# A change to a kernel

A Trainium2 kernel in raw Bass. Each change is traced through the code before it is run; then its result is given, and at the end why.

## The inputs

From the reference program:

~~~python
kernel_name = 'mk_flamingo_gated_d2_seqx_r4_61b352'
~~~

The reference program's inputs, by name, type and shape:

~~~text
x: float32 [4, 512, 512]
ctx_1024: float32 [4, 512, 256]
g_xattn: float32 [2]
g_ffn: float32 [2]
L0_xattn_Wq: float32 [128, 256]
L0_xattn_bq: float32 [128]
L0_xattn_Wk: float32 [128, 256]
L0_xattn_bk: float32 [128]
L0_ffn_pweight: float32 [512, 512, 4]
L0_ffn_nweight: float32 [512, 512, 4]
L0_ffn_exps: float32 [4]
L0_ffn_bexps: float32 [4]
L0_ffn_mask_weight: float32 [4]
L0_ffn_scale: float32 [1]
L0_ffn_pbias: float32 [512, 4]
L0_ffn_nbias: float32 [512, 4]
L0_ffn_biasscale: float32 [1]
L1_xattn_Wq: float32 [512, 2048]
L1_xattn_Wk: float32 [256, 2048]
L1_xattn_Wv: float32 [256, 2048]
L1_xattn_Wo: float32 [2048, 512]
L1_xattn_gq: float32 [128]
L1_xattn_gk: float32 [128]
L1_ffn_topk_idx: int32 [2, 256, 4]
L1_ffn_topk_weight: float32 [2, 256, 4]
L1_ffn_gate_weight: float32 [16, 352, 512]
L1_ffn_up_weight: float32 [16, 352, 512]
L1_ffn_down_weight: float32 [16, 512, 352]
~~~

## The kernel

This version passes the check below. Parts that the changes do not touch are left out, as marked.

~~~python
from contextlib import ExitStack
import concourse.bass as bass
from concourse import mybir
F32 = mybir.dt.float32
F32R = mybir.dt.float32r
I32 = mybir.dt.int32
ALU = mybir.AluOpType
ACT = mybir.ActivationFunctionType
AX_X = mybir.AxisListType.X
P = 128
B, S, D, C = 4, 512, 512, 256
NT = S // P
DT = D // P
CT = C // P
H, HD = 16, 128
NBITS = 4
E, I, TOPK = 16, 352, 4
PAIRS = NT * TOPK
NB = (NT * P * TOPK + E * (P - 1)) // P
NBW = 32
IT = -(-I // P)
HALF = I // 2
GU = 2 * DT * HALF
DN = IT * D
HW = IT * P
ITEMS = [(h, 0) for h in range(H)] + [(h, b) for h in range(H) for b in range(1, B)]
NI = len(ITEMS)
T0 = H + 4
# ... lines 29 to 37 left out
L0_ORDER = stages("""
    Q0 R0 S0 T0 Q1 P0 S1 C0 C1 T1 C2 C3 P1 Q2 C4 C5 S2 C6 T2 C7 Q3 P2 D0 C8 C9 S3 C10 T3 C11 P3 D1 C12 C13 C14 C15
    E0 E1 E2 E3 D2 E4 E5 E6 E7 D3 E8 E9 F1 E10 E11 F0 E12 E13 F2 E14 E15 X0 x0 F3 X1""")
ACT_ORDER = stages("""
    K0 K1 K2 Q0 G0 R0 K3 S0 T0 A0 Q1 A1 P0 A2 A3 S1 K4 A4 A5 G1 T1 P1 K5 A6 Q2 A7 G2 d0 A8 G3 S2 A9 G4 W0 G5 A10 T2
    G6 G7 P2 Q3 A11 A12 A13 G8 W1 d1 G9 G10 S3 D0 G11 T3 G12 W2 P3 G13 A14 G14 G15 A15 W3 D1 d2 D2 d3 D3 f1 F1 f0 F0
    H0 f2 F2 X0 f3 x0 F3 z0 X1""")
DVE_ORDER = stages("""
    Y0 K0 K1 K2 Z0 Q0 R0 S0 G0 T0 m0 Q1 P0 S1 m1 C0 C1 T1 C2 C3 P1 G1 Q2 m2 G2 S2 C4 G3 C5 T2 G4 C6 G5 C7 G6 P2 G7
# ... lines 47 to 65 left out
MOMENTS, NMOMENTS = numbered("mCE", DVE_ORDER)
SHIFT = {key: n for n, key in enumerate(key for key in POOL_ORDER if key[0] in "CE")}
NORMS = [key for key in ACT_ORDER if key[0] in "df"]
LAST_TURN = {this: TURN[last[0].upper(), last[1]] for last, this in zip(NORMS, NORMS[1:])}
WIDE, _ = numbered("CE", L0_ORDER)
# ... lines 71 to 80 stand in the diff
LAST = {b: max(t for t in range(NI) if ITEMS[t][1] == b) for b in range(B)}
def flamingo_kernel(nc, x, xT, ctxT, vecs, w0, bits, w1, w_gu, w_dn, topk_idx, topk_w, x0_dram, rows_dram, y_dram, out):
    x_tiles = x.rearrange("(b i p) d -> b p i d", b=B, p=P)
    out_tiles = out.rearrange("(b i p) d -> b p i d", b=B, p=P)
    with ExitStack() as ctx:
        def sb(name, shape, dt=F32):
            return ctx.enter_context(nc.sbuf_tensor(name, shape, dt))
        def sem(name):
            return ctx.enter_context(nc.semaphore(name))
        def hi_lo(name, shape):
            return [sb(f"{name}_{part}", shape, F32R) for part in ("hi", "lo")]
        def f32(ap):
            return ap.bitcast(F32)
# ... lines 94 to 96 left out
        with nc.sbuf_tensor("xnT_raw", [P, 2, B * DT * S], F32) as xnT_raw:
            pass
        xnT = hi_lo("xnT", [P, B, DT, S])
        with nc.sbuf_tensor("cT_raw", [P, 2, B * CT * S], F32) as cT_raw:
            pass
        with nc.sbuf_tensor("cT_round", [P, 2, B * CT * S], F32R) as cT_round:
            pass
        cT = hi_lo("cT", [P, B, CT, S])
        probT = hi_lo("probT", [P, NT, S])
        kv = hi_lo("kv", [P, 2, 2, S])
        qT = hi_lo("qT", [P, 2, S])
        oT = hi_lo("oT", [P, S])
# ... lines 109 to 113 left out
        sqs = hi_lo("sqs", [P, S])
        prob = sb("prob", [P, NT, S])
# ... lines 116 to 136 left out
        neg_max = sb("neg_max", [P, 2, NT])
        neg_bias = sb("neg_bias", [P, 2, NT])
        row_sum = sb("row_sum", [P, 2, NT])
        inv_sum = sb("inv_sum", [P, 2, NT])
# ... lines 141 to 152 left out
        def squares(t):
            return (prob if t == 0 else xn)[:, 0, :]
        def key_scratch(t):
            return (prob if t == 0 else xn)[:, 1, :].rearrange("p (i c) -> p i c", i=NT)
# ... lines 157 to 159 left out
        w0s = oT
# ... lines 161 to 164 left out
        before = wo[1][:, PAIRS * E:PAIRS * E + P]
        every = wo[1][:, PAIRS * E + P:PAIRS * E + 2 * P]
        block_of = prob[:, 3, :].rearrange("p (c b) -> p c b", c=PAIRS)
# ... lines 168 to 171 left out
        place = [t[:].rearrange("p (c q) -> p c q", c=NT) for t in (oT[0], oT[1], wo[0], wo[1])]
# ... lines 173 to 177 left out
            return cT[part][:, 0, n - 1, :] if n <= CT else cT[part][:, n - 2, :, :]
        wf = [t[:, :, :, :].rearrange("p a b c -> p (a b) c") for t in kv]
        s_bank = [ctx.enter_context(nc.psum_tensor(f"s_bank{i}", [P, 512], F32)) for i in range(2)]
        t_bank = [ctx.enter_context(nc.psum_tensor(f"t_bank{i}", [P, 512], F32)) for i in range(2)]
        w_bank = [ctx.enter_context(nc.psum_tensor(f"w_bank{i}", [P, 512], F32)) for i in range(2)]
# ... lines 183 to 188 stand in the diff
        x_in = [sem(f"x_in{b}") for b in range(B)]
        xT_in = [sem(f"xT_in{b}") for b in range(B)]
        split_in = [sem(f"split_in{i}") for i in range(2 + B)]
        planes_in = [sem(f"planes_in{i}") for i in range(4)]
        wq_in, wkv_in, wo_in = sem("wq_in"), sem("wkv_in"), sem("wo_in")
# ... lines 194 to 213 left out
        kv_mm, kv_first, kv_second, k_squares, k_scaled, v_hi, v_lo = (
            sem("kv_mm"), sem("kv_first"), sem("kv_second"), sem("k_squares"), sem("k_scaled"), sem("v_hi"), sem("v_lo"))
        kT_mm, kT_hi, kT_lo = sem("kT_mm"), sem("kT_hi"), sem("kT_lo")
        q_mm, q_hi, q_lo, q_squared, sq_lo, q_ss_mm, q_ss_own, q_ss_out, q_scale_ready = (
            sem("q_mm"), sem("q_hi"), sem("q_lo"), sem("q_squared"), sem("sq_lo"), sem("q_ss_mm"), sem("q_ss_own"),
            sem("q_ss_out"), sem("q_scale_ready"))
        s_mm, s_max, p_exp, p_turned, p_hi, p_lo = (
            sem("s_mm"), sem("s_max"), sem("p_exp"), sem("p_turned"), sem("p_hi"), sem("p_lo"))
        pv_mm, o_hi, o_lo, w_mm, w_added = sem("pv_mm"), sem("o_hi"), sem("o_lo"), sem("w_mm"), sem("w_added")
        k_own, own_max, own_inv = sem("k_own"), sem("own_max"), sem("own_inv")
# ... lines 224 to 236 left out
        def need(eng, s, per, t, c):
            wait(eng, s, per * t + c)
# ... lines 239 to 259 left out
        def _(sp):
# ... lines 261 to 295 left out
            def store(b):
                sp.wait_ge(w_added, 4 * (LAST[b] + 1))
# ... lines 298 to 300 left out
            def gate_up_weights(b, half, e):
# ... lines 302 to 308 left out
                sp.dma_start(chunk(c, GU, chunk_raw),
                             w_gu[bass.ds(e, 1), half, :, :].rearrange("a p (u s) -> p (a u) s", u=2)).then_inc(arrived, 16)
# ... lines 311 to 321 left out
            for t in range(NI + 2):
# ... lines 323 to 332 left out
                if t == LAST[0] + 2:
                    sp.wait_ge(w_added, 4 * (LAST[0] + 1))
                    sp.dma_start(x0_dram.rearrange("(i p) d -> p i d", p=P), x_sb[:, 0, :, :]).then_inc(x0_out, 16)
                if t == T0 - 1:
# ... lines 337 to 341 left out
                    sp.wait_ge(q_mm, LAST[0] + 1)
# ... lines 343 to 353 left out
                if b == NB + 1:
                    sp.wait_ge(b_hi, NB)
                    sp.wait_ge(rows_mm, NB)
# ... lines 357 to 363 left out
            for i in range(NT):
                sp.wait_ge(w_added, 4 * LAST[3] + i + 1)
# ... lines 366 to 368 left out
        def _(pe):
            def product(dst, left, right, first=True, last=True):
                (lh, ll), (rh, rl) = left, right
                pe.matmul(dst, lh, rl, start=first, stop=False)
                pe.matmul(dst, lh, rh, start=False, stop=False)
                return pe.matmul(dst, ll, rh, start=False, stop=last)
            def turn(n, tile, ready, count):
# ... lines 376 to 379 left out
                for j in range(4):
                    last = pe.transpose(turn_bank(n)[:, j * P:(j + 1) * P], tile[:, j * P:(j + 1) * P], ident[:])
                last.then_inc(turned, 1)
            pe.wait_ge(ident_ready, 2)
            def turn_keys(t):
                need(pe, k_scaled, 1, t, 1)
                if t:
                    need(pe, p_lo, 4, t - 1, 2)
                for j in range(NT):
                    last = pe.transpose(t_bank[0][:, j * P:(j + 1) * P], kv_raw[:, j, 0:HD], ident[:])
                last.then_inc(kT_mm, 1)
            def step(t):
                u, w, b = t - 1, t - 2, t - T0
                proj, score, value = t < NI, 0 <= u < NI, w >= 0
                up, down = 0 <= b < NB, 0 < b <= NB
                packed = up or down
                def key_turn():
                    if 0 < t < NI:
                        turn_keys(t)
                def scores(i):
                    if not score:
                        return
# ... lines 402 to 409 stand in the diff
                        return
# ... lines 411 to 420 stand in the diff
                    if not value:
                        return
                    need(pe, p_lo, 4, w, 4)
                    need(pe, v_lo, 1, w, 1)
                    need(pe, kv_second, 1, min(u, NI - 1), 1)
                    for j in range(NT):
# ... lines 427 to 443 stand in the diff
                        return
                    if half == 0:
                        pe.wait_ge(wkv_lo, SET[t] + 1)
                        need(pe, q_lo, 1, u, 1)
                        need(pe, q_squared, 2, u, 2)
                    else:
                        need(pe, kv_second, 1, u, 1)
                        if value:
                            need(pe, o_lo, 1, w, 1)
                    for a in range(2):
                        t0 = (2 * half + a) * P
                        for cj in range(CT):
                            last = product(j_bank[1 - half][:, a * 2 * HD:(a + 1) * 2 * HD],
                                           [c[:, ITEMS[t][1], cj, t0:t0 + P] for c in cT],
                                           [c[:, cj, :] for c in wkv], cj == 0, cj == CT - 1)
                    last.then_inc(kv_mm, 1)
                def query(tiles):
# ... lines 461 to 465 left out
                    for dj in tiles:
                        last = product(j_bank[1][:], [a[:, dj * HD:(dj + 1) * HD] for a in wq],
                                       [a[:, ITEMS[t][1], dj, :] for a in xnT], dj == 0, dj == DT - 1)
                    if DT - 1 in tiles:
                        last.then_inc(q_mm, 1)
                def query_squares():
                    if not score:
                        return
                    need(pe, sq_lo, 1, u, 1)
                    need(pe, kT_lo, 1, u, 1)
                    every_row = ones[:, 0:1].to_broadcast([P, P])
                    pe.matmul(t_bank[0][:], every_row, sqs[0][:], start=True, stop=False)
                    pe.matmul(t_bank[0][:], every_row, sqs[1][:], start=False, stop=True).then_inc(q_ss_mm, 1)
                def ranks():
# ... lines 480 to 483 left out
                    for c in range(PAIRS - 1):
                        last = pe.matmul(
# ... lines 486 to 488 left out
                    last.then_inc(ranks_mm, 1)
                    pe.matmul(w_bank[1][:, 0:PAIRS * E], every, oh, start=True, stop=True).then_inc(ranks_mm, 1)
                def table():
                    pe.wait_ge(place_ready, 1 + NT)
                    for c in range(PAIRS):
                        last = pe.matmul(w_bank[1][:, 0:NBW], place[c // TOPK][:, c % TOPK, :],
                                         token_in[:, c, :], start=c == 0, stop=c == PAIRS - 1)
                    last.then_inc(table_mm, 1)
                def turn_rows():
# ... lines 498 to 503 left out
                    for j in range(DT):
                        last = pe.transpose(w_bank[1][:, j * P:(j + 1) * P], row_raw[:, j * P:(j + 1) * P], ident[:])
                    last.then_inc(rows_mm, 1)
                def gate_up(half):
# ... lines 508 to 519 left out
                    for dj in range(DT):
                        at = dj % 2 * 2 * HALF
                        last = product(w_bank[1][:, 0:2 * HALF], [a[:, dj * P:(dj + 1) * P] for a in rowT],
                                       [a[:, dj // 2, at:at + 2 * HALF] for a in parts], dj == 0, dj == DT - 1)
                    last.then_inc(done, 1)
                def turn_inner():
# ... lines 526 to 529 left out
                    for j in range(IT):
                        last = pe.transpose(w_bank[1][:, j * P:(j + 1) * P], h_row[:, j * P:(j + 1) * P], ident[:])
                    last.then_inc(h_turned, 1)
                def project_down():
# ... lines 534 to 538 left out
                    need(pe, w_added, 4, w, 0)
                    hi, lo = chunk(c, DN, chunk_hi), chunk(c, DN, chunk_lo)
                    edge = DN // 2 - D
                    pieces = [(0, 0, 0, D), (1, 0, D, edge), (1, edge, 0, D - edge), (2, 0, D - edge, D)]
                    for j in range(IT):
                        here = [a[:, j * P:(j + 1) * P] for a in hT]
                        for n, (of, to, at, width) in enumerate(pieces):
                            if of == j:
                                half = n // 2
# ... lines 548 to 553 stand in the diff
                    query_squares()
                turn_rows()
                project_down()
                if packed:
                    query_squares()
                values()
                key_value(0)
                gate_up(0)
                probs(0)
                scores(2)
# ... lines 564 to 566 left out
                project_out(0)
                scores(3)
                probs(1)
                query((0, 1))
                if packed:
                    project_out(1)
                probs(2)
                gate_up(1)
                if packed:
                    key_turn()
                    project_out(2)
                query((2, 3))
                if packed:
                    turn_inner()
                    probs(3)
                    project_out(3)
                else:
                    project_out(1)
# ... lines 585 to 591 left out
            for kind, b in L0_ORDER:
# ... lines 593 to 600 left out
                elif kind == "Q":
# ... lines 602 to 604 left out
                    for cj, n in ((0, 0), (0, 1), (1, 0), (1, 1)) if b == 0 else ((0, 0), (1, 0), (0, 1), (1, 1)):
# ... lines 606 to 608 left out
                        last = product(s_bank[n][:], [t[:, at:at + P] for t in w0s],
                                       [t[:, b, cj, :] for t in cT], cj == 0, cj == CT - 1)
                        if cj == CT - 1:
                            last.then_inc(qk0_mm, 1)
                elif kind in "ST":
                    pe.wait_ge(qk0_lo, 2 * (b + 1))
                    for i in HALVES[kind]:
                        if b and i >= 2:
                            pe.wait_ge(e0_exp, PROB["S", b] + i - 1)
                        product(energy_bank(b, i)[:], [t[:, 0, i * P:(i + 1) * P] for t in qT],
                                [t[:, 1, :] for t in qT]).then_inc(e0_mm, 1)
                elif kind in "CE":
# ... lines 621 to 628 left out
                    for j in range(DT):
                        last = product(w_bank[n % 2][:], [t[:, b, j, i * P:(i + 1) * P] for t in xnT],
                                       [t[:, j, :] for t in right], j == 0, j == DT - 1)
                    last.then_inc(wide_mm, 1)
# ... lines 633 to 640 left out
        def _(act):
            def copy_hi(dst, src):
                return nc.scalar.copy(dst, src)
            def turned_tile(kind, b, i, n):
                act.wait_ge(turned, n + 1)
                dst = probT[0][:, :, i * P:(i + 1) * P] if kind == "P" else xnT[0][:, b, :, i * P:(i + 1) * P]
                copy_hi(dst, turn_bank(n)[:].rearrange("p (j q) -> p j q", j=4)).then_inc(turned_hi, 1)
# ... lines 648 to 651 left out
            def split_wkv(t):
                act.wait_ge(wkv_in, 16 * (SET[t] + 1))
                need(act, kv_mm, 2, t - 1, 2)
                copy_hi(wkv[0][:, :, :].rearrange("p a c -> p (a c)"), stage[:, 0, :]).then_inc(wkv_hi, 1)
            def split_wq(t):
                act.wait_ge(wq_in, 16 * (SET[t] + 1))
                need(act, q_mm, 1, t - 1, 1)
                copy_hi(wq[0][:], stage[:, 1, :]).then_inc(wq_hi, 1)
            def split_wo(t):
                act.wait_ge(wo_in, 16 * (SET[t] + 1))
                need(act, w_mm, 4, t - 1, 4)
                if t == 0:
                    act.wait_ge(table_mm, 1)
                copy_hi(wo[0][:], stage[:, 2, :]).then_inc(wo_hi, 1)
            def step(t):
                u, w, b = t - 1, t - 2, t - T0
                proj, score, value = t < NI, 0 <= u < NI, w >= 0
                up, down = 0 <= b < NB, 0 < b <= NB
                packed = up or down
                def softmax(i):
                    if not score:
# ... lines 673 to 679 stand in the diff
                    if not score:
# ... lines 681 to 693 stand in the diff
                    need(act, kv_mm, 2, t, 1)
                    need(act, kT_mm, 1, u, 1)
                    need(act, v_lo, 1, u, 1)
                    nc.scalar.copy(kv_raw[:, 0:2, :],
                                   j_bank[1][:].rearrange("p (a c) -> p a c", a=2)).then_inc(kv_first, 1)
                def second_rows():
# ... lines 700 to 702 left out
                    nc.scalar.copy(kv_raw[:, 2:4, :],
                                   j_bank[0][:].rearrange("p (a c) -> p a c", a=2)).then_inc(kv_second, 1)
                def values_rows():
# ... lines 706 to 708 left out
                    need(act, pv_mm, 1, w, 1)
                    copy_hi(kv[0][:, t % 2, 1, :].rearrange("p (j c) -> p j c", j=NT),
# ... lines 711 to 720 left out
                def query_hi():
# ... lines 722 to 725 left out
                    copy_hi(qT[0][:, t % 2, :], j_bank[1][:]).then_inc(q_hi, 1)
# ... lines 727 to 732 left out
                def query_squares():
                    if not proj:
                        return
                    need(act, q_lo, 1, t, 1)
                    need(act, q_ss_mm, 1, u, 1)
                    nc.scalar.activation(sqs[0][:], j_bank[1][:], ACT.Square).then_inc(q_squared, 1)
                    need(act, q_ss_out, 1, u, 1)
                    nc.scalar.activation(squares(t), j_bank[1][:], ACT.Square).then_inc(q_squared, 1)
                def gate_up_hi(half):
# ... lines 742 to 752 left out
                    copy_hi(chunk(c, GU, chunk_hi), chunk(c, GU, chunk_raw)).then_inc(done, 1)
                def down_hi():
# ... lines 755 to 757 left out
                    copy_hi(chunk(3 * b + 2, DN, chunk_hi), chunk(3 * b + 2, DN, chunk_raw)).then_inc(d_hi, 1)
                def rows_to_hi():
# ... lines 760 to 762 left out
                    act.wait_ge(q_mm, LAST[0] + 1)
                    wait(act, b_mm, b)
                    copy_hi(rowT[0], w_bank[1][:]).then_inc(rows_hi, 1)
                def gate_tanh(half):
                    if not up:
                        return
                    if half == 0:
# ... lines 770 to 773 left out
                    nc.scalar.activation(h_row[:, half * HALF:(half + 1) * HALF], w_bank[1][:, 0:HALF],
                                         ACT.Tanh, scale=0.5).then_inc(tanh_ready, 1)
                def inner_hi():
# ... lines 777 to 780 left out
                    copy_hi(hT[0], w_bank[1][:, 0:HW]).then_inc(h_hi, 1)
                def key_parts():
                    first_rows()
                    second_rows()
                    key_squares()
                def key_query_parts():
                    query_hi()
# ... lines 788 to 793 stand in the diff
                rows_to_hi()
                if packed:
                    if fresh(w):
                        split_wo(w)
                    if fresh(t):
                        split_wq(t)
                    values_hi()
                    softmax(0)
                    softmax(1)
                    first_rows()
                    gate_tanh(0)
                    probs_hi(0)
                    gate_up_hi(1)
                    softmax(2)
                    key_squares()
                    values_rows()
                    softmax(3)
                else:
                    softmax(0)
                    values_hi()
                    softmax(1)
# ... lines 815 to 819 left out
                    probs_hi(0)
                    second_rows()
                    key_squares()
                    softmax(2)
                    softmax(3)
                probs_hi(1)
# ... lines 826 to 838 left out
            for kind, b in ACT_ORDER:
# ... lines 840 to 842 left out
                if kind == "K":
                    act.wait_ge(split_in[b], 16)
                    copy_hi(split_part(0, b), split_stage[b]).then_inc(split_hi, 1)
                elif kind == "A":
                    of, i = divmod(b, NT)
                    act.wait_ge(xT_in[of], 16)
                    copy_hi(xnT[0][:, of, :, i * P:(i + 1) * P], raw_columns(of)[:, :, i * P:(i + 1) * P]).then_inc(
# ... lines 850 to 859 left out
                elif kind in "ST":
                    def scaled(i):
                        act.wait_ge(e0_inv, PROB["S", b] + i + 1)
                        nc.scalar.mul(prob[:, i, :], prob[:, i, :], inv_sum[:, b % 2, i:i + 1]).then_inc(e0_scaled, 1)
# ... lines 864 to 890 left out
                elif kind == "W":
                    act.wait_ge(bit_added, NBITS * (b + 1))
                    copy_hi(wf[0][:, b, :], bit_acc).then_inc(wf_hi, 1)
# ... lines 894 to 914 left out
        def _(dve):
# ... lines 916 to 920 left out
            def lower(dst, src, hi):
                return nc.vector.tensor_tensor(dst, src, hi, ALU.subtract)
# ... lines 923 to 933 left out
            def turned_tile(kind, b, i, n):
# ... lines 935 to 937 left out
                lower(where[1], turn_bank(n)[:].rearrange("p (j q) -> p j q", j=4), f32(where[0])).then_inc(
# ... lines 939 to 944 left out
            def bit_weights():
                dve.wait_ge(gates_tanh, 1)
                dve.wait_ge(mask_tanh, 1)
                then_wait(nc.vector.tensor_scalar(small[:, 4:8], small[:, 0:4], 0.5, 0.5, ALU.mult, ALU.add))
# ... lines 949 to 952 left out
            def bias_columns():
# ... lines 954 to 965 left out
                then_wait(nc.vector.tensor_scalar(bias, bias, ROUND, None, ALU.add))
                then_wait(nc.vector.tensor_scalar(bias, bias, -ROUND, 1.0 / steps, ALU.add, ALU.mult))
# ... lines 968 to 982 left out
            def slots():
# ... lines 984 to 991 left out
                then_wait(nc.vector.tensor_reduce(blocks, scratch, AX_X, ALU.add))
# ... lines 993 to 995 left out
                then_wait(nc.vector.tensor_reduce(first, scratch, AX_X, ALU.add))
# ... lines 997 to 1000 left out
                then_wait(nc.vector.tensor_reduce(slot_f, scratch, AX_X, ALU.add))
            def places():
                then_wait(nc.vector.tensor_scalar(block_f, slot_f, 0.5 / P - 0.5, None, ALU.add))
                then_wait(nc.vector.tensor_scalar(block_f, block_f, ROUND, None, ALU.add))
                then_wait(nc.vector.tensor_scalar(block_f, block_f, -ROUND, None, ALU.add))
# ... lines 1006 to 1010 left out
            def block_experts():
                then_wait(nc.vector.tensor_tensor(ends, first, blocks, ALU.add))
                then_wait(nc.vector.tensor_tensor(ended, column[:, 0:NBW].unsqueeze(2).to_broadcast([P, NBW, E]),
                                                  ends.unsqueeze(1).to_broadcast([P, NBW, E]), ALU.is_ge))
                then_wait(nc.vector.tensor_reduce(block_e, ended, AX_X, ALU.add))
# ... lines 1016 to 1020 left out
            def spot(i):
                c = slice(TOPK * i, TOPK * (i + 1))
# ... lines 1023 to 1026 left out
            def tokens():
                dve.wait_ge(table_mm, 1)
                nc.vector.tensor_copy(slot_token[:], w_bank[1][:, 0:NBW]).then_inc(table_ready, 1)
            def step(t):
                u, w, b = t - 1, t - 2, t - T0
                proj, score, value = t < NI, 0 <= u < NI, w >= 0
                up, down = 0 <= b < NB, 0 < b <= NB
                packed = up or down
                combine = b - NB - 3
                def maximum(i):
# ... lines 1037 to 1043 stand in the diff
                        return
                    need(dve, q_ss_mm, 1, u, 1)
                    own = squares(u).rearrange("p (i q) -> p i q", i=NT)
                    nc.vector.scalar_tensor_tensor(
                        out=own, in0=t_bank[0][:].rearrange("p (i q) -> p i q", i=NT), scalar=HD * EPS,
                        in1=ident[:].unsqueeze(1).to_broadcast([P, NT, P]), op0=ALU.add, op1=ALU.mult).then_inc(
                            q_ss_own, 1)
                    need(dve, q_ss_own, 1, u, 1)
                    nc.vector.tensor_reduce(q_ss[:, u % 2, :], own, AX_X, ALU.add).then_inc(q_ss_out, 1)
                def shift(i):
                    if not score:
                        return
                    if i == 0:
                        need(dve, q_scale_ready, 1, u, 1)
                    need(dve, own_max, 4, u, i + 1)
                    nc.vector.tensor_scalar(neg_bias[:, u % 2, i:i + 1], neg_max[:, u % 2, i:i + 1],
                                            q_scale[:, u % 2, i:i + 1], None, ALU.mult).then_inc(s_max, 1)
                def inverses():
                    if not value:
                        return
                    nc.vector.reciprocal(inv_sum[:, w % 2, :], row_sum[:, w % 2, :]).then_inc(own_inv, 1)
                    need(dve, own_inv, 2, w, 1)
                    nc.vector.tensor_scalar(inv_sum[:, w % 2, :], inv_sum[:, w % 2, :], tanh_g[:, 1:2], None,
                                            ALU.mult).then_inc(own_inv, 1)
                def values_lo():
                    if not value:
# ... lines 1070 to 1081 stand in the diff
                    need(dve, kv_first, 1, t, 1)
                    need(dve, kv_second, 1, t, 1)
                    need(dve, pv_mm, 1, w, 1)
                    nc.vector.tensor_copy(kv[0][:, t % 2, 1, :].rearrange("p (j c) -> p j c", j=NT),
                                          kv_raw[:, :, HD:2 * HD]).then_inc(v_hi, 1)
                def second_rows():
# ... lines 1088 to 1091 left out
                    need(dve, v_lo, 1, u, 1)
                    nc.vector.tensor_copy(kv_raw[:, 2:4, :],
                                          j_bank[0][:].rearrange("p (a c) -> p a c", a=2)).then_inc(kv_second, 1)
                def add_of(w, i):
                    if w < 0:
                        return
                    need(dve, w_mm, 4, w, i + 1)
                    if i == 0:
# ... lines 1100 to 1106 stand in the diff
                def add_before(i):
                    add_of(w - 1, i)
                def query_lo():
                    if not proj:
                        return
                    need(dve, q_hi, 1, t, 1)
                    lower(qT[1][:, t % 2, :], j_bank[1][:], f32(qT[0][:, t % 2, :])).then_inc(q_lo, 1)
                def key_lo():
# ... lines 1115 to 1117 left out
                    nc.vector.scalar_tensor_tensor(
                        out=kv[1][:, t % 2, 0, :], in0=t_bank[0][:], scalar=gain[:], in1=f32(kv[0][:, t % 2, 0, :]),
                        op0=ALU.mult, op1=ALU.subtract).then_inc(kT_lo, 1)
                def gate_up_lo():
# ... lines 1122 to 1124 left out
                    lower(chunk(3 * b, GU, chunk_lo), chunk(3 * b, GU, chunk_raw),
                          f32(chunk(3 * b, GU, chunk_hi))).then_inc(a_lo, 1)
                def copy_y():
# ... lines 1128 to 1131 left out
                    nc.vector.tensor_copy(y_row, w_bank[0][:]).then_inc(y_copied, 1)
                def rows_to_lo():
# ... lines 1134 to 1136 left out
                    lower(rowT[1], w_bank[1][:], f32(rowT[0])).then_inc(rows_lo, 1)
                def inner(half):
                    if not up:
                        return
                    dve.wait_ge(tanh_ready, 2 * b + half + 1)
                    here = h_row[:, half * HALF:(half + 1) * HALF]
                    nc.vector.scalar_tensor_tensor(out=here, in0=here, scalar=1.0, in1=w_bank[1][:, 0:HALF],
                                                   op0=ALU.add, op1=ALU.mult).then_inc(gate_ready, 1)
                    dve.wait_ge(gate_ready, 2 * b + half + 1)
                    nc.vector.tensor_tensor(here, w_bank[1][:, HALF:2 * HALF], here, ALU.mult).then_inc(h_ready, 1)
                def inner_lo():
# ... lines 1148 to 1150 left out
                    lower(hT[1], w_bank[1][:, 0:HW], f32(hT[0])).then_inc(h_lo, 1)
                def take(k):
# ... lines 1153 to 1156 left out
                        dve.wait_ge(x0_back, 16)
                    if k == 0:
                        dve.wait_ge(y_back[combine], 16 * TOPK)
                    else:
                        dve.wait_ge(y_added, n)
# ... lines 1162 to 1167 stand in the diff
                    gate_up_lo()
                    rows_to_lo()
                    copy_y()
                    squares_out()
                    inverses()
                    values_lo()
                    shift(0)
                    shift(1)
                else:
                    squares_out()
                    maximum(0)
                    maximum(1)
                    shift(0)
                    shift(1)
                    inverses()
# ... lines 1183 to 1192 left out
                if t == T0 - 2:
                    dve.wait_ge(w_added, 4 * (LAST[0] + 1))
                    batch_moments(0, NMOMENTS)
                if t == T0 - 1:
                    dve.wait_ge(x0_out, 16)
                    dve.wait_ge(rstd_ready, NMOMENTS // NT + 1)
                    for i in range(NT):
                        here = x_sb[:, 0, i, :]
# ... lines 1201 to 1209 left out
                if packed:
# ... lines 1211 to 1213 left out
                    shift(2)
                    second_rows()
                    add(0)
                    maximum(3)
                    shift(3)
                    probs_lo(1)
                    add(1)
                    probs_lo(2)
                    inner(1)
                    key_lo()
                    add(2)
                    query_lo()
                    inner_lo()
                    add(3)
                    probs_lo(3)
                else:
                    probs_lo(0)
                    maximum(2)
                    shift(2)
# ... lines 1233 to 1236 left out
                    add(0)
                    maximum(3)
                    shift(3)
                    if t == 1:
                        spot(2)
                        spot(3)
                    take(3)
                    probs_lo(1)
                    probs_lo(2)
# ... lines 1246 to 1251 stand in the diff
                        add(3)
            for kind, b in DVE_ORDER:
                if kind in "DF":
                    for i in range(NT):
                        turned_tile(kind, b, i, TURN[kind, b] + i)
                elif kind == "Y":
                    bit_weights()
                elif kind == "Z":
                    bias_columns()
                elif kind == "m":
                    dve.wait_ge(x_in[b], 16)
                    batch_moments(b, MOMENTS[kind, b])
                elif kind == "R":
# ... lines 1265 to 1267 left out
                elif kind == "K" and b < 3:
                    dve.wait_ge(split_hi, b + 1)
                    lower(split_part(1, b), split_stage[b], f32(split_part(0, b))).then_inc(split_lo, 1)
                elif kind == "Q":
                    for n, bias in enumerate((BQ, BK)):
                        dve.wait_ge(qk0_hi, 2 * b + n + 1)
                        nc.vector.scalar_tensor_tensor(
                            out=qT[1][:, n, :], in0=s_bank[n][:], scalar=vec[:, bias:bias + 1],
                            in1=f32(qT[0][:, n, :]), op0=ALU.add, op1=ALU.subtract).then_inc(qk0_lo, 1)
                elif kind in "ST":
                    def inverse(i):
                        dve.wait_ge(e0_exp, PROB["S", b] + i + 1)
                        nc.vector.reciprocal(inv_sum[:, b % 2, i:i + 1], row_sum[:, b % 2, i:i + 1]).then_inc(
                            e0_inv, 1)
                    for i in HALVES[kind]:
                        dve.wait_ge(e0_mm, PROB["S", b] + i + 1)
# ... lines 1284 to 1292 left out
                elif kind in "CE":
                    n, moment, (b, i) = WIDE[kind, b], MOMENTS[kind, b], divmod(b, NT)
                    here = x_sb[:, b, i, :]
                    dve.wait_ge(wide_mm, n + 1)
                    if kind == "C":
                        dve.wait_ge(row_gains, 2 * b + 2)
                        nc.vector.scalar_tensor_tensor(
                            out=here, in0=w_bank[n % 2][:], scalar=row_gain[:, b, i:i + 1], in1=here,
                            op0=ALU.mult, op1=ALU.add).then_inc(wide_added, 1)
                    else:
                        dve.wait_ge(bias_added, NT * b + i + 1)
                        nc.vector.scalar_tensor_tensor(
                            out=here, in0=w_bank[n % 2][:], scalar=row_shift[:, b, i:i + 1], in1=here,
                            op0=ALU.subtract, op1=ALU.add).then_inc(wide_added, 1)
# ... lines 1307 to 1312 left out
                elif kind == "G":
# ... lines 1314 to 1321 left out
                    else:
                        dve.wait_ge(bit_added, b)
                        nc.vector.scalar_tensor_tensor(out=bit_acc, in0=stage[:, 2 * (b % 2), :],
                                                       scalar=bit_w[:, n:n + 1], in1=bit_acc, op0=ALU.mult,
                                                       op1=ALU.add).then_inc(bit_added, 1)
# ... lines 1327 to 1333 left out
        def _(pool):
            def lower(dst, src, hi):
                return nc.gpsimd.tensor_tensor(dst, src, hi, ALU.subtract)
            def inverse_deviations(n, b):
                pool.wait_ge(moments, NT * (n + 1))
                wait(pool, rstd_ready, n)
                nc.gpsimd.tensor_tensor(var_eps[:], mean_var[:, b, :, 1], eps[:], ALU.add).then_inc(var_ready, 1)
# ... lines 1341 to 1343 left out
            def lower_weights(dst, slot, n, hi_done, lo_done):
                hi, lo = dst
                pool.wait_ge(hi_done, n + 1)
                lower(lo, stage[:, slot, :], f32(hi)).then_inc(lo_done, 1)
# ... lines 1348 to 1358 left out
            def step(t):
# ... lines 1360 to 1375 left out
                def take_y(k):
# ... lines 1377 to 1379 left out
                    if i == 0 and k == 0:
                        pool.wait_ge(y_out, 16 * NB)
# ... lines 1382 to 1387 left out
                def gate_up_lo():
# ... lines 1389 to 1392 left out
                    lower(chunk(c, GU, chunk_lo), chunk(c, GU, chunk_raw), f32(chunk(c, GU, chunk_hi))).then_inc(b_lo, 1)
                def down_lo():
# ... lines 1395 to 1398 left out
                    lower(chunk(c, DN, chunk_lo), chunk(c, DN, chunk_raw), f32(chunk(c, DN, chunk_hi))).then_inc(d_lo, 1)
                def scale_keys():
# ... lines 1401 to 1403 left out
                    nc.gpsimd.tensor_tensor(k_ms[:], k_ss[:], eps[:], ALU.add).then_inc(k_own, 1)
# ... lines 1405 to 1410 left out
                def values_lo():
                    if not proj:
                        return
                    hi, lo = [a[:, t % 2, 1, :].rearrange("p (j c) -> p j c", j=NT) for a in kv]
                    need(pool, v_hi, 1, t, 1)
                    lower(lo, kv_raw[:, :, HD:2 * HD], f32(hi)).then_inc(v_lo, 1)
                def squares_lo():
                    if not proj:
                        return
                    need(pool, q_squared, 2, t, 2)
                    lower(sqs[1][:], squares(t), f32(sqs[0][:])).then_inc(sq_lo, 1)
# ... lines 1422 to 1426 left out
                if t == T0 - 2:
# ... lines 1428 to 1436 left out
                take_y(2)
                values_lo()
                take_y(3)
                if t == T0 - 1:
                    pool.wait_ge(table_ready, 1)
# ... lines 1442 to 1448 stand in the diff
                    lower_wq(0)
                    nc.gpsimd.iota(column, pattern=[[1, P]], base=0, channel_multiplier=0,
                                   allow_small_or_imprecise_dtypes=True).then_inc(columns_ready, 1)
                    nc.gpsimd.iota(token.rearrange("p (i k) -> p i k", i=NT), pattern=[[P, NT], [0, TOPK]], base=0,
                                   channel_multiplier=1, allow_small_or_imprecise_dtypes=True).then_inc(
                                       columns_ready, 1)
                if kind == "K" and b >= 3:
                    pool.wait_ge(split_hi, b + 1)
                    pool.wait_ge(split_lo, b)
                    lower(split_part(1, b), split_stage[b], f32(split_part(0, b))).then_inc(split_lo, 1)
                elif kind == "A":
                    of, i = divmod(b, NT)
                    pool.wait_ge(xT_hi, b + 1)
                    here = slice(i * P, (i + 1) * P)
                    lower(xnT[1][:, of, :, here], raw_columns(of)[:, :, here], f32(xnT[0][:, of, :, here])).then_inc(
                        xT_lo, 1)
                elif kind in "mCE":
# ... lines 1466 to 1482 left out
                elif kind == "B":
                    pool.wait_ge(turned_lo, TURN["R", 0] + 1)
                    pool.wait_ge(xn_ready, XN["d", b] + NT)
                    for i in range(NT):
                        nc.gpsimd.tensor_tensor(x_sb[:, b, i, :], x_sb[:, b, i, :], bias_t,
                                                ALU.add).then_inc(bias_added, 1)
# ... lines 1489 to 1493 left out
                elif kind == "W":
                    pool.wait_ge(wf_hi, b + 1)
                    lower(wf[1][:, b, :], bit_acc, f32(wf[0][:, b, :])).then_inc(wf_lo, 1)
# ... lines 1497 to 1545 left out
~~~

## The check

Each version is built for the chip and then run in the instruction-level simulator with its race detector on. The run must end, and the outputs must be finite and agree with the reference within bounds. A version can fail by a data race, a semaphore race, a deadlock, NaN or inf, wrong values, a read of memory that it has not written, or a refusal by the build. The simulator fills memory that was never written with NaN and refuses most reads of bytes that still belong to an earlier tile.

## Change 1, to the kernel above

~~~diff
--- before.py
+++ after.py
@@ -71,10 +71,12 @@
 PROB, _ = numbered("ST", L0_ORDER)
 HALVES = {"S": range(NT // 2), "T": range(NT // 2, NT)}
 P_BANK = (1, 0, 1, 1)
+LAST_SCORES = NI
+LAST_VALUES = NI + 1
 def fresh(t):
     return 0 <= t < NI and (t == 0 or ITEMS[t][0] != ITEMS[t - 1][0])
 def deferred(t):
-    return not (T0 <= t <= T0 + NB) and t not in (LAST[0] + 2, T0 - 1, NI + 1)
+    return not (T0 <= t <= T0 + NB) and t not in (LAST[0] + 2, T0 - 1, LAST_SCORES, LAST_VALUES)
 SET = [sum(fresh(s) for s in range(t + 1)) - 1 for t in range(NI)]
 SETS = SET[-1] + 1
 SET_HEAD = [ITEMS[t][0] for t in range(NI) if fresh(t)]
@@ -183,6 +185,14 @@
         j_bank = [ctx.enter_context(nc.psum_tensor(f"j_bank{i}", [P, 512], F32)) for i in range(2)]
         def turn_bank(n):
             return (t_bank + j_bank)[n % 4] if n < EARLY else (s_bank + t_bank[1:] + j_bank[:1])[(n - EARLY) % 4]
+        def score_bank(t, i):
+            return (s_bank[0], s_bank[1], j_bank[1], s_bank[0])[i] if t == LAST_SCORES else s_bank[i % 2]
+        def prob_bank(t, i):
+            return (t_bank[1], t_bank[0], s_bank[1], j_bank[1])[i] if t == LAST_SCORES else t_bank[P_BANK[i]]
+        def value_bank(half):
+            return (j_bank[0], t_bank[0])[half][:, 0:S // 2]
+        def out_bank(t, i):
+            return (w_bank + s_bank)[i] if t == LAST_VALUES else w_bank[i % 2]
         def energy_bank(b, i):
             return (s_bank + w_bank)[i] if b == 0 else s_bank[i % 2]
         vec_in, idx_in = sem("vec_in"), sem("idx_in")
@@ -402,8 +412,8 @@
                     if i == 0:
                         need(pe, q_lo, 1, u, 1)
                         need(pe, kT_lo, 1, u, 1)
-                    need(pe, p_exp, 4, u, i - 1)
-                    product(s_bank[i % 2][:], [a[:, u % 2, i * P:(i + 1) * P] for a in qT],
+                    need(pe, p_exp, 4, u, (0, 0, 0, 1)[i] if t == LAST_SCORES else i - 1)
+                    product(score_bank(t, i)[:], [a[:, u % 2, i * P:(i + 1) * P] for a in qT],
                             [a[:, u % 2, 0, :] for a in kv]).then_inc(s_mm, 1)
                 def probs(i):
                     if not score:
@@ -411,10 +421,10 @@
                     need(pe, p_exp, 4, u, i + 1)
                     if i == 1:
                         need(pe, q_ss_out, 1, u, 1)
-                    else:
+                    elif t != LAST_SCORES:
                         need(pe, p_lo, 4, u, (0, None, 1, 3)[i])
                     for j in range(4):
-                        last = pe.transpose(t_bank[P_BANK[i]][:, j * P:(j + 1) * P], prob[:, i, j * P:(j + 1) * P],
+                        last = pe.transpose(prob_bank(t, i)[:, j * P:(j + 1) * P], prob[:, i, j * P:(j + 1) * P],
                                             ident[:])
                     last.then_inc(p_turned, 1)
                 def values():
@@ -427,17 +437,30 @@
                         last = product(j_bank[0][:], [a[:, w % 2, 1, j * P:(j + 1) * P] for a in kv],
                                        [a[:, j, :] for a in probT], j == 0, j == NT - 1)
                     last.then_inc(pv_mm, 1)
+                def last_values(half):
+                    here = slice(half * S // 2, (half + 1) * S // 2)
+                    need(pe, p_lo, 4, w, 2 + 2 * half)
+                    need(pe, v_lo, 1, w, 1)
+                    for j in range(NT):
+                        last = product(value_bank(half), [a[:, w % 2, 1, j * P:(j + 1) * P] for a in kv],
+                                       [a[:, j, here] for a in probT], j == 0, j == NT - 1)
+                    last.then_inc(pv_mm, 1)
                 def project_out(i):
                     if not value:
                         return
+                    if t == LAST_VALUES and i == 2:
+                        need(pe, o_lo, 1, w, 2)
                     if i == 0:
                         need(pe, o_lo, 1, w, 1)
                         pe.wait_ge(wo_lo, SET[w] + 1)
                         if w == 0:
                             pe.wait_ge(table_ready, 1)
                         wait(pe, y_copied, min(b, NB))
-                    need(pe, w_added, 4, w, i if packed else i - 1)
-                    product(w_bank[0 if packed else i % 2][:], [a[:, i * P:(i + 1) * P] for a in oT],
+                    if t == LAST_VALUES:
+                        need(pe, w_added, 4, w, 0)
+                    else:
+                        need(pe, w_added, 4, w, i if packed else i - 1)
+                    product(w_bank[0][:] if packed else out_bank(t, i)[:], [a[:, i * P:(i + 1) * P] for a in oT],
                             [a[:] for a in wo]).then_inc(w_mm, 1)
                 def key_value(half):
                     if not proj:
@@ -548,6 +571,28 @@
                                 last = product(w_bank[0][:, to:to + width], here,
                                                [a[:, half, at:at + width] for a in (hi, lo)], j == 0, j == IT - 1)
                     last.then_inc(d_mm, 1)
+                if t == LAST_SCORES:
+                    scores(0)
+                    query_squares()
+                    scores(1)
+                    scores(2)
+                    values()
+                    probs(0)
+                    scores(3)
+                    probs(1)
+                    project_out(0)
+                    project_out(1)
+                    probs(2)
+                    project_out(2)
+                    probs(3)
+                    project_out(3)
+                    return
+                if t == LAST_VALUES:
+                    last_values(0)
+                    last_values(1)
+                    for i in range(NT):
+                        project_out(i)
+                    return
                 scores(0)
                 scores(1)
                 if not packed:
@@ -673,7 +718,7 @@
                         return
                     need(act, s_max, 4, u, i + 1)
                     need(act, p_turned, 4, u - 1, i + 1)
-                    nc.scalar.activation(prob[:, i, :], s_bank[i % 2][:], ACT.Exp,
+                    nc.scalar.activation(prob[:, i, :], score_bank(t, i)[:], ACT.Exp,
                                          bias=neg_bias[:, u % 2, i:i + 1], scale=q_scale[:, u % 2, i:i + 1],
                                          accum_out=row_sum[:, u % 2, i:i + 1]).then_inc(p_exp, 1)
                 def probs_hi(i):
@@ -681,13 +726,17 @@
                         return
                     need(act, p_turned, 4, u, i + 1)
                     copy_hi(probT[0][:, :, i * P:(i + 1) * P],
-                            t_bank[P_BANK[i]][:].rearrange("p (j q) -> p j q", j=4)).then_inc(p_hi, 1)
+                            prob_bank(t, i)[:].rearrange("p (j q) -> p j q", j=4)).then_inc(p_hi, 1)
                 def values_hi():
                     if not value:
                         return
                     need(act, pv_mm, 1, w, 1)
                     need(act, w_mm, 4, w - 1, 4)
                     copy_hi(oT[0][:], j_bank[0][:]).then_inc(o_hi, 1)
+                def last_values_hi(half):
+                    need(act, pv_mm, 1, w, 1 + half)
+                    need(act, w_mm, 4, w - 1, 4)
+                    copy_hi(oT[0][:, half * S // 2:(half + 1) * S // 2], value_bank(half)).then_inc(o_hi, 1)
                 def first_rows():
                     if not proj:
                         return
@@ -788,6 +837,21 @@
                     key_hi()
                 if t == 0:
                     return key_parts, key_query_parts, query_squares
+                if t == LAST_SCORES:
+                    softmax(0)
+                    softmax(1)
+                    values_hi()
+                    probs_hi(0)
+                    softmax(2)
+                    probs_hi(1)
+                    softmax(3)
+                    probs_hi(2)
+                    probs_hi(3)
+                    return
+                if t == LAST_VALUES:
+                    last_values_hi(0)
+                    last_values_hi(1)
+                    return
                 if fresh(t):
                     split_wkv(t)
                 gate_up_hi(0)
@@ -1037,7 +1101,7 @@
                     if not score:
                         return
                     need(dve, s_mm, 4, u, i + 1)
-                    nc.vector.tensor_reduce(neg_max[:, u % 2, i:i + 1], s_bank[i % 2][:], AX_X, ALU.max,
+                    nc.vector.tensor_reduce(neg_max[:, u % 2, i:i + 1], score_bank(t, i)[:], AX_X, ALU.max,
                                             negate=True).then_inc(own_max, 1)
                 def squares_out():
                     if not score:
@@ -1070,12 +1134,16 @@
                         return
                     need(dve, o_hi, 1, w, 1)
                     lower(oT[1][:], j_bank[0][:], f32(oT[0][:])).then_inc(o_lo, 1)
+                def last_values_lo(half):
+                    here = slice(half * S // 2, (half + 1) * S // 2)
+                    need(dve, o_hi, 1, w, 1 + half)
+                    lower(oT[1][:, here], value_bank(half), f32(oT[0][:, here])).then_inc(o_lo, 1)
                 def probs_lo(i):
                     if not score:
                         return
                     need(dve, p_hi, 4, u, i + 1)
                     hi, lo = [a[:, :, i * P:(i + 1) * P] for a in probT]
-                    lower(lo, t_bank[P_BANK[i]][:].rearrange("p (j q) -> p j q", j=4), f32(hi)).then_inc(p_lo, 1)
+                    lower(lo, prob_bank(t, i)[:].rearrange("p (j q) -> p j q", j=4), f32(hi)).then_inc(p_lo, 1)
                 def values_rows():
                     if not proj:
                         return
@@ -1100,7 +1168,7 @@
                         need(dve, own_inv, 2, w, 2)
                     here = x_sb[:, ITEMS[w][1], i, :]
                     nc.vector.scalar_tensor_tensor(
-                        out=here, in0=w_bank[0 if packed else i % 2][:], scalar=inv_sum[:, w % 2, i:i + 1],
+                        out=here, in0=w_bank[0][:] if packed else out_bank(t, i)[:], scalar=inv_sum[:, w % 2, i:i + 1],
                         in1=here, op0=ALU.mult, op1=ALU.add).then_inc(w_added, 1)
                 def add(i):
                     add_of(w, i)
@@ -1162,6 +1230,38 @@
                     here = x_sb[:, 0, combine, :]
                     nc.vector.scalar_tensor_tensor(out=here, in0=taken(combine, k), scalar=pair_w[:, n:n + 1],
                                                    in1=here, op0=ALU.mult, op1=ALU.add).then_inc(y_added, 1)
+                def last_squares_lo():
+                    need(dve, q_squared, 2, t, 2)
+                    lower(sqs[1][:], squares(t), f32(sqs[0][:])).then_inc(sq_lo, 1)
+                if t == LAST_SCORES:
+                    squares_out()
+                    inverses()
+                    maximum(0)
+                    maximum(1)
+                    shift(0)
+                    shift(1)
+                    maximum(2)
+                    shift(2)
+                    add_before(3)
+                    values_lo()
+                    maximum(3)
+                    shift(3)
+                    probs_lo(0)
+                    add(0)
+                    probs_lo(1)
+                    add(1)
+                    probs_lo(2)
+                    probs_lo(3)
+                    add(2)
+                    add(3)
+                    return
+                if t == LAST_VALUES:
+                    inverses()
+                    last_values_lo(0)
+                    last_values_lo(1)
+                    for i in range(NT):
+                        add(i)
+                    return
                 if packed:
                     maximum(0)
                     maximum(1)
@@ -1246,6 +1346,8 @@
                     query_lo()
                     add(1)
                     key_lo()
+                    if t == NI - 1:
+                        last_squares_lo()
                     probs_lo(3)
                     add(2)
                     if not deferred(t):
@@ -1442,7 +1544,8 @@
                     pool.wait_ge(rows_out, 16)
                     take_rows(0)
                 down_lo()
-                squares_lo()
+                if t != NI - 1:
+                    squares_lo()
             for kind, b in POOL_ORDER:
                 if kind == "H":
                     lower_wkv(0)
~~~

### Trace

1. The hunks in order.
 - Constants: `LAST_SCORES`=64 and `LAST_VALUES`=65 (NI = 16+48 = 64). `deferred(64)` turns false.
 - Bank helpers: `score_bank`, `prob_bank`, `value_bank`, `out_bank`, over s, t, j and w banks. There is no new allocation.
 - PE: altered waits in `scores`, `probs` and `project_out`; new `last_values`; own orders for t=64 and t=65.
 - Act: bank helpers in `softmax` and `probs_hi`, new `last_values_hi`, own orders.
 - DVE: the same for `maximum`, `probs_lo` and the adds, new `last_values_lo`, `last_squares_lo` at t=63, own orders.
 - Pool: `squares_lo` is skipped at t=63.

2. Are the early returns dropping work? T0=20 and NB=(2048+2032)//128=31, so at t=64 b=44: up, down and packed are false, and combine=10. proj is false, which empties the query, key and value-row work. What remains at t=64 is scores/probs for u=63 and values/project/add for w=62; at t=65 it is w=63. The new lists name four of each, apart from values: one call at t=64, two halves at t=65. Step 63 is deferred, so add(3) of w=61 is outstanding; `add_before(3)` at t=64 supplies it, and t=64 itself performs add(3). At t=65 no `add_before` is needed. w_added totals 256, which is what SP's `4 * LAST[3] + i + 1` wants for i=3.

3. `sq_lo` now has two incrementing engines. Can the wait at 64 be met wrongly, or can the DVE overtake Pool's 63rd increment? `last_squares_lo` waits q_squared>=128. Both Act squares of t=63 follow `need(act, q_ss_mm, 1, u, 1)` = 63, and PE issues that matmul after `need(pe, sq_lo, 1, u, 1)` = 63. Pool's last increment therefore precedes the DVE's. The same chain covers the write of `sqs[1]`: its last reader is the matmul that raised q_ss_mm to 63. Reading `xn[:,0,:]` and `sqs[0]` follows q_squared. Both inputs are SBUF tensors starting at partition 0, so the Vector quadrant hang described in the Trainium skill (VectorE: DVE Perf Modes) does not arise.

4. Could the DVE block at t=63? It sits there before `probs_lo(3)`. Act's squares need q_lo 64 (`query_lo`, earlier on DVE), q_ss_mm 63 and q_ss_out 63 (both early in the step). Act's tail, lines 826-838, is left out; even if its squares follow `probs_hi(3)`, that needs PE `probs(3)`, which asks p_lo 4u+3, supplied by `probs_lo(2)` earlier on DVE. `project_out(3)` asks w_added 4w+2, supplied by add(1), also earlier. Nothing printed before the squares needs `probs_lo(3)`.

5. Banks for scores at t=64.
 - scores(0) and scores(1) wait p_exp>=252, so the exps of u=62 out of both s banks are finished, and their maxima before them.
 - scores(2) writes j_bank[1], last holding the query of item 63, read by `query_hi`, `query_lo` and two Squares. Its own wait is only 252. The PE's `query_squares` stands in front, waiting sq_lo 64, which follows q_squared 128 and hence q_lo 64. All four reads are over.
 - scores(3) writes s_bank[0] on p_exp 4·63+1=253: softmax(0) is done, and maximum(0) came before its s_max. Ordered.

6. Banks for probs at t=64; the p_lo waits were dropped.
 - probs(0), t_bank[1]: the last readers are probs 3 of u=62. `values()` earlier on PE waits p_lo 252.
 - probs(1), t_bank[0]: q_ss_out 64 covers the squares read; `query_squares` itself waited kT_lo 64 for the key copies.
 - probs(2), s_bank[1]: p_exp 255 includes softmax(1) at 254.
 - probs(3), j_bank[1]: p_exp 256 includes softmax(2).
 The Act and DVE reads of each bank are chained p_turned, p_hi, p_lo, so the two never collide in one bank. This matters, since the Trainium skill (PSUM) says that even two reads from different engines in one bank and quadrant collide.

7. probT: `probs_hi(0)` overwrites what values of w=62 reads. Act runs `values_hi` first, waiting pv_mm 63. DVE's low half follows p_hi. Closed. `values()` into j_bank[0] waits kv_second 64, past the copy of the second key/value rows.

8. Cycle hunt at t=64.
 - PE: S0, squares, S1, S2, values, P0, S3, P1, O0, O1, P2, O2, P3, O3.
 - DVE: squares_out needs q_ss_mm 64, present. M0, M1, shifts, M2 need only S0..S2 and q_scale_ready (Pool, from q_ss_out; some of its lines are unseen but unchanged). add_before(3) needs w_mm 248 from step 63. values_lo needs o_hi 63, after softmax 0 and 1.
 - M3 needs S3, which needs P0, which needs p_exp 253. Supplied.
 - O0 needs o_lo 63, given before M3; O1 needs w_added 248, from add_before(3).
 - P2 needs p_exp 255; Act reaches softmax(2) after probs_hi(0), whose P0 is earlier on PE.
 - O2 needs w_added 249 = add(0), after probs_lo(0). P3 needs softmax(3), which follows probs_hi(1) (P1 earlier) and s_max 256. add(2) and add(3) come last with neither PE nor Act at t=64 blocked on them.
 No cycle.

9. t=65, values. `last_values(0)` waits p_lo 252+2=254 and reads probT columns 0:256, exactly blocks i=0,1 across all four j. Half 1 waits 256 for columns 256:512. Does half 0 race with the late writes of blocks 2,3? The columns are disjoint. j_bank[0] was released by o_lo 63 (awaited at O0 of t=64); t_bank[0] by p_lo 254. Each half has its own bank with a start at j=0, so neither `first_mm` disturbs the other.

10. t=65, copies. pv_mm reaches 64 and 65, matching `1 + half` with w=63. `last_values_hi` waits w_mm 252, so PE has finished with the old oT, both halves; the DVE's write of oT[1] follows through o_hi. o_lo reaches 64 and 65; `project_out(0)` waits 64 and `project_out(2)` waits 63+2=65. Columns 0:256 serve i=0,1 and 256:512 serve i=2,3. Act on t_bank[0] while the DVE reads j_bank[0] is two banks.

11. t=65, outputs. All four wait w_added 252, freeing w_bank[0] and w_bank[1]. s_bank[0] was last read by softmax(3): p_exp 256, awaited by P3. s_bank[1] held probs 2: p_lo 256 was awaited. The adds read `out_bank` with the same index after w_mm 253..256.

12. Scalars. `inverses` at t=65 reads row_sum slot 1, complete since the DVE waited p_hi 256; it writes inv_sum slot 1, last used by add_before(3) for w=61, whose w_added 248 PE awaited at O1 of t=64, before the P3 that p_hi 256 follows. At t=64 it writes slot 0 while add_before(3) uses slot 1. The wo set stays: items 61, 62 and 63 share head 15.

13. Weighing. No printed line gives a fault. The riskiest access is scores(2) into j_bank[1] with its weak own wait; `need(pe, sq_lo, 1, u, 1)` in the preceding `query_squares`, fed by `need(dve, q_squared, 2, t, 2)`, closes it. The residual doubt is the unseen Act tail of step 63 and the treatment of `sq_lo` raised by two engines. The forecast is a pass.

Verdict before the run: it passes the check (chance of passing: 88 in 100).

### Result

The version passed the check. It also gave the right result on a Trainium2 chip.

## Why change 1 passed

A near version failed with a data race:

~~~text
PsumBankConflict: PSUM bank conflict (core 0): PE WRITE(s_bank1) and the earlier DVE READ(s_bank1) both use PSUM bank 1, partitions 0-31, and nothing orders them: the earlier instruction is DVE instruction #2083 and engine PE is only synchronized with DVE instructions through #2082.
Prior Instruction I-20691 : DVE TensorReduce wait:S[s_mm]>=256 out=[dt.float32@neg_max_set+7:[[8, 128], [1, 1]]] in=[dt.float32@s_bank1_set:[[512, 128], [1, 512]]] op=AluOpType.max axis=AxisListType.X negate=True  update:S[own_max]++1
[cut]
~~~

From that version to this one:

~~~diff
--- before.py
+++ after.py
@@ -187,5 +187,5 @@
             return (t_bank + j_bank)[n % 4] if n < EARLY else (s_bank + t_bank[1:] + j_bank[:1])[(n - EARLY) % 4]
         def score_bank(t, i):
-            return j_bank[1] if t == LAST_SCORES and i == 2 else s_bank[i % 2]
+            return (s_bank[0], s_bank[1], j_bank[1], s_bank[0])[i] if t == LAST_SCORES else s_bank[i % 2]
         def prob_bank(t, i):
             return (t_bank[1], t_bank[0], s_bank[1], j_bank[1])[i] if t == LAST_SCORES else t_bank[P_BANK[i]]
@@ -413,5 +413,5 @@
                         need(pe, q_lo, 1, u, 1)
                         need(pe, kT_lo, 1, u, 1)
-                    need(pe, p_exp, 4, u, 0 if t == LAST_SCORES and i == 2 else i - 1)
+                    need(pe, p_exp, 4, u, (0, 0, 0, 1)[i] if t == LAST_SCORES else i - 1)
                     product(score_bank(t, i)[:], [a[:, u % 2, i * P:(i + 1) * P] for a in qT],
                             [a[:, u % 2, 0, :] for a in kv]).then_inc(s_mm, 1)
~~~

The easiest place to break is `s_bank[1]` at t=64. PE issues `scores(3)` before `probs(2)`, and `prob_bank` puts `probs(2)` in `s_bank[1]`. Its only counting wait is `need(pe, p_exp, 4, u, i + 1)`, that is 4·63+3 = 255. That covers `softmax(1)` at 254, but neither reader of scores 3.

The passing line `(s_bank[0], s_bank[1], j_bank[1], s_bank[0])[i]` keeps scores 3 out of that bank. Its wait becomes 4·63+1 = 253, when `softmax(0)`, and before it `maximum(0)`, have finished with `s_bank[0]`.

In the near version `s_bank[i % 2]` put scores 3 in `s_bank[1]`, with wait 254. The message names the DVE read: TensorReduce on `s_bank1_set`, waiting `s_mm`>=256, which is `maximum(3)`. The PE write is likely `probs(2)`; the message gives no instruction for it. Its wait of 255 does not include `softmax(3)`, so nothing orders it after `maximum(3)`.

The deciding rule is from the PSUM page: two engines on one bank and quadrant must be ordered, whatever the addresses. The message applies the same rule. The passing version was also right on the chip; the near version on a chip is not run.

The trace in hindsight. Step 6 decided it, with step 5: `probs(2)` into `s_bank[1]` at 255 suffices only because scores 3 sits in `s_bank[0]` on 253. Step 6 closed the very access where the near version raced, though step 13 ranked scores(2) into `j_bank[1]` as the riskiest. Step 4 worked around the left-out Act tail, and step 8 leaned on partly unseen Pool lines for `q_scale_ready`. The pass settles both for the simulator, as well as the doubt about `sq_lo` being raised by two engines, which step 3 had already ordered from printed lines.

To carry over. When scores and transposes share PSUM banks in a reordered step, list each bank's occupants in PE issue order and check that each new write's wait count, or an earlier wait on PE, covers every reader, on both engines, of the occupant just before it.
